# Final gating phase: the of_v addition moves from GpSimd to VectorE, masking is split into halves, and the of_v and base loads move to the ScalarE queue

A Trainium2 kernel in raw Bass, reviewed for correctness before it was run.

## The reference

~~~python
import numpy as np
import jax
import jax.numpy as jnp
def _softmax(x, axis=-1):
    return jax.nn.softmax(x, axis=axis)
def _gelu(x):
    return jax.nn.gelu(x, approximate=True)
def _silu(x):
    return jax.nn.silu(x)
def _sigmoid(x):
    return jax.nn.sigmoid(x)
def _layernorm(x, axis=-1, eps=1e-5):
    m = jnp.mean(x, axis=axis, keepdims=True)
    v = jnp.var(x, axis=axis, keepdims=True)
    return (x - m) / jnp.sqrt(v + eps)
def _scatter_add(tgt, idx, src, axis=0):
    return tgt.at[idx].add(src)
def _segment_sum(src, seg, n):
    return jax.ops.segment_sum(src, seg, n)
kernel_name = 'mk_adj_seq_d1_adj_256_0780d2'
def setup_inputs(seed: int = 0):
    np.random.seed(seed)
    _w = jnp.asarray
    def _rec_inputs():
        import jax
        import jax.numpy as jnp
        _gk = jax.random.key(seed)
        x = -9.806e-05 + 1 * jax.random.normal(jax.random.fold_in(_gk, 1), (16, 1024, 256), jnp.float32)
        _a = jax.random.bernoulli(jax.random.fold_in(_gk, 2), 0.03125, (1024, 1024))
        _a = jnp.logical_or(_a, jnp.swapaxes(_a, -1, -2))
        _a = jnp.logical_or(_a, jnp.eye(1024, dtype=bool))
        _af = _a.astype(jnp.float32)
        _af = _af * jax.random.uniform(jax.random.fold_in(_gk, 3), (1024, 1024), jnp.float32, 0.05, 0.189921)
        adj = _af
        return x, adj
    x, adj = _rec_inputs()
    def _L0_gnn_setup():
        import jax, jax.numpy as jnp
        import numpy as np
        B, C, D = (16, 128, 256)
        key = jax.random.key(seed)
        ks = jax.random.split(key, 12)
        s = 0.05
        return {'h_t': jax.random.normal(ks[0], (B, C, D), jnp.float32), 'A_a': jax.random.normal(ks[1], (C, C), jnp.float32) * s, 'A_m': jax.random.normal(ks[2], (C, C), jnp.float32) * s, 'W1': jax.random.normal(ks[3], (2 * D, D), jnp.float32) * s, 'b1': jax.random.normal(ks[4], (D,), jnp.float32) * s, 'W2': jax.random.normal(ks[5], (D, 1), jnp.float32) * s, 'b2': jax.random.normal(ks[6], (1,), jnp.float32) * s, 'Wa': jax.random.normal(ks[7], (D, D), jnp.float32) * s, 'ba': jax.random.normal(ks[8], (D,), jnp.float32) * s, 'Wm': jax.random.normal(ks[9], (D, D), jnp.float32) * s, 'bm': jax.random.normal(ks[10], (D,), jnp.float32) * s, 'beta1': jnp.float32(1.0), 'beta2': jnp.float32(1.0), 'beta3': jnp.float32(1.0)}
    _L0_gnn_all = _L0_gnn_setup()
    _L0_gnn_in = {k: v for k, v in _L0_gnn_all.items() if k in ('W1', 'b1', 'W2', 'b2', 'Wa', 'ba', 'Wm', 'bm', 'beta1', 'beta2', 'beta3', )}
    del _L0_gnn_all
    return {
        "x": x,
        "adj": adj,
        "L0_gnn_W1": _L0_gnn_in["W1"],
        "L0_gnn_b1": _L0_gnn_in["b1"],
        "L0_gnn_W2": _L0_gnn_in["W2"],
        "L0_gnn_b2": _L0_gnn_in["b2"],
        "L0_gnn_Wa": _L0_gnn_in["Wa"],
        "L0_gnn_ba": _L0_gnn_in["ba"],
        "L0_gnn_Wm": _L0_gnn_in["Wm"],
        "L0_gnn_bm": _L0_gnn_in["bm"],
        "L0_gnn_beta1": _L0_gnn_in["beta1"],
        "L0_gnn_beta2": _L0_gnn_in["beta2"],
        "L0_gnn_beta3": _L0_gnn_in["beta3"],
    }
def reference(x, adj, L0_gnn_W1, L0_gnn_b1, L0_gnn_W2, L0_gnn_b2, L0_gnn_Wa, L0_gnn_ba, L0_gnn_Wm, L0_gnn_bm, L0_gnn_beta1, L0_gnn_beta2, L0_gnn_beta3):
    import jax
    import jax.numpy as jnp
    def _L0_gnn_ref(h_t, A_a, A_m, W1, b1, W2, b2, Wa, ba, Wm, bm, beta1, beta2, beta3):
        import jax, jax.numpy as jnp
        import numpy as np
        B, C, D = (16, 128, 256)
        d = h_t.shape[-1]
        pre_u = jnp.einsum('bud,dk->buk', h_t, W1[:d])
        pre_v = jnp.einsum('bvd,dk->bvk', h_t, W1[d:])
        hidden = jax.nn.relu(pre_u[:, :, None, :] + pre_v[:, None, :, :] + b1)
        S = jax.nn.sigmoid(jnp.einsum('buvk,ko->buvo', hidden, W2)[..., 0] + b2[0])
        a_t = jnp.einsum('buv,bud->bvd', S * A_a, h_t)
        m_t = jnp.einsum('uv,bud->bvd', A_m, h_t) * h_t
        z_t = beta1 * h_t + beta2 * (jnp.einsum('bvd,de->bve', a_t, Wa) + ba) + beta3 * (jnp.einsum('bvd,de->bve', m_t, Wm) + bm)
        return z_t
    x = _L0_gnn_ref(x, adj, adj, L0_gnn_W1, L0_gnn_b1, L0_gnn_W2, L0_gnn_b2, L0_gnn_Wa, L0_gnn_ba, L0_gnn_Wm, L0_gnn_bm, L0_gnn_beta1, L0_gnn_beta2, L0_gnn_beta3)
    return x
_drawn_inputs = setup_inputs
def setup_inputs(seed=0):
    import zlib
    import numpy as np
    out = dict(_drawn_inputs(seed))
    spreads = {}
    factors = {'L0_gnn_b1': 8.0}
    for name, (base, spread) in spreads.items():
        noise = np.random.default_rng([zlib.crc32(name.encode()), seed]).standard_normal(out[name].shape)
        drawn = base * np.exp(spread * noise) if base else spread * noise
        out[name] = jnp.asarray(drawn.astype(out[name].dtype))
    for name, factor in factors.items():
        out[name] = (out[name] * factor).astype(out[name].dtype)
    return out
~~~

## The kernel before

This version passed the check below.

Parts that the change does not touch are left out, as marked.

~~~python
import concourse.bass as bass
from concourse import mybir
from contextlib import ExitStack
def gnn_edges_kernel(nc, x, adj, W1, b1, W2, b2, Wa, ba, Wm, bm, beta1, beta2, beta3, out):
    fp32 = mybir.dt.float32
    fp32r = mybir.dt.float32r
    i32 = mybir.dt.int32
    ALU = mybir.AluOpType
    ACT = mybir.ActivationFunctionType
    AX = mybir.AxisListType.X
    B, N, D = x.shape
    P = 128
    NT, DT = N // P, D // P
    BANK = 512
    HT = NT // 2
    UB = VB = 64
    ST, NJ = N // UB, N // VB
    NBLK = ST * NJ
    PAIRS = NBLK // 2
    TILES = 2
    SLOTS = TILES * P
    LEFT = NT * TILES
    PASSES = P * N // SLOTS
    HALVES = 2
    GW = 16
    NG = D // GW
    CW = D + 2
    LATE = D // 2
    EG = NG // 2
    ROW = B * D
    FAR = float(2 * N * N)
    VG = 4
    NGRP = NJ // VG
    PKS = 8
    RING_D, RING_A, RING_S = 3, 2, 4
    ACT_UNITS = (3, 3)
    rows_dram = nc.dram_tensor("rows_dram", (N, 2, HALVES, ROW), fp32, kind="Internal").ap()
    whole_dram = nc.dram_tensor("whole_dram", (N * 2, ROW), fp32, kind="Internal").ap()
    hWa_dram = nc.dram_tensor("hWa_dram", (B, N, D), fp32, kind="Internal").ap()
    base_dram = nc.dram_tensor("base_dram", (B, N, D), fp32, kind="Internal").ap()
    pick_dram = nc.dram_tensor("pick_dram", (NBLK, VB, 2 * SLOTS), fp32, kind="Internal").ap()
    linear_dram = nc.dram_tensor("linear_dram", (2, N, B), fp32, kind="Internal").ap()
    sum_dram = nc.dram_tensor("sum_dram", (N * N, B), fp32, kind="Internal").ap()
    whole_rows = whole_dram.rearrange("(n w) k -> n w k", w=2)
    ctx = ExitStack()
    with ctx:
        def sb(name, shape, dt=fp32, scope=ctx):
            return scope.enter_context(nc.sbuf_tensor(name, shape, dt))
        def pb(name, shape, scope=ctx):
            return scope.enter_context(nc.psum_tensor(name, shape, fp32))
        def sem(name):
            return ctx.enter_context(nc.semaphore(name))
# ... lines 53 to 90 left out
        def left_indices(dve, link, found, out_u, out_v, out_at, base, n):
            u_, v_, far_ = left_tmp[:, 0, 0:n], left_tmp[:, 1, 0:n], left_tmp[:, 2, 0:n]
            TS, TT, STT = nc.vector.tensor_scalar, nc.vector.tensor_tensor, nc.vector.scalar_tensor_tensor
# ... lines 94 to 101 left out
        with ExitStack() as phase:
# ... lines 103 to 119 left out
            with ExitStack() as part:
# ... lines 121 to 224 left out
                ORDER_LINKS = 38
# ... lines 226 to 231 left out
                with nc.Block() as block:
# ... lines 233 to 243 left out
                    def _(dve):
# ... lines 245 to 249 left out
                        TS, TT, STT = nc.vector.tensor_scalar, nc.vector.tensor_tensor, nc.vector.scalar_tensor_tensor
# ... lines 251 to 331 left out
            RW, RPK = 3, 4
# ... lines 333 to 404 left out
            ZROWS = N * N * B // (P * 1024)
            ZPER = ZROWS // B
            sum_fill = sum_dram.rearrange("(z p k) b -> z p (k b)", p=P, z=ZROWS)
            PER = 10
            FIRST = [2 + NJ * t // PER for t in range(NT)]
            USES = NT + 4
# ... lines 411 to 423 left out
            LAST_OF = sorted({PAIRS // 2 - 1, *(pairs_of(b)[-1] for b in range(B) if len(pairs_of(b)))})
# ... lines 425 to 428 left out
            with nc.Block() as block:
                @block.sync
                def _(sp):
# ... lines 432 to 444 left out
                    for b in range(B):
# ... lines 446 to 456 left out
                        for i in range(2):
                            sp.wait_ge(ring_free[i], USES * (b + 1))
                        sp.dma_start(base_dram[b, :, :].rearrange("(t p) d -> p t d", p=P), base[:]).then_inc(base_stored, 16)
                        if b + 2 < B:
                            load_h(b + 2)
# ... lines 462 to 473 left out
                def _(pe):
# ... lines 475 to 516 left out
                    for b in range(B):
# ... lines 518 to 539 left out
                        for i in range(DT * 2 * NT):
# ... lines 541 to 551 left out
                            if i % 2 == 0 and lo + (i - 6) // 2 - 2 in pairs:
                                index_pair(lo + (i - 6) // 2 - 2)
                            if i >= 27 and left is not None:
                                if i == 29:
                                    waits(pe, acc_taken, takes_before(pairs.stop))
# ... lines 557 to 584 left out
                @block.scalar
                def _(act):
                    def take_turned(b):
                        act.wait_ge(hT_psum, b * DT + 1)
                        nc.scalar.copy(hT[:, 0, :], wide[:, 0:N]).then_inc(hT_ready, 1)
                    def high(b, t):
                        g = b * NT + t
                        for i in range(2):
                            act.wait_ge(ring_free[i], USES * b + t + 1)
                        nc.scalar.copy(split[:, g % RW, :, 0, :], whole[:, g % RW, :, 0:D]).then_inc(high_ready, 1)
                    take_turned(0)
                    for b in range(B):
                        for t in range(NT):
                            g = b * NT + t
                            act.wait_ge(ring_full[0], USES * b + t + 1)
                            waits(act, rows_stored[g % RW], 32 * (g // RW))
                            waits(act, slot_free, g - RW + 1)
                            nc.scalar.copy(whole[:, g % RW, 0, :], ring[:, 0:CW]).then_inc(ring_free[0], 1)
                            if t >= 1:
                                high(b, t - 1)
                        high(b, NT - 1)
                        waits(act, hWa_stored, b * 16)
                        for i in range(HT):
                            act.wait_ge(ring_full[i % 2], USES * b + NT + i // 2 + 1)
                            nc.scalar.copy(hWa[:, 2 * i:2 * i + 2, :].rearrange("p t k -> p (t k)"),
                                           ring[:, i % 2 * BANK:(i % 2 + 1) * BANK]).then_inc(ring_free[i % 2], 1)
                        second = tile_at(b + 1)
                        if second is not None:
                            act.wait_ge(rank_ready, second + 1)
                            if second >= 2:
                                act.wait_ge(ranked, unit_of[(second - 1) * NJ - 1] + 1)
                            for q in range(2):
                                nc.scalar.copy(cells[second % 2][q * UB:(q + 1) * UB, :, q * VB:(q + 1) * VB],
# ... lines 618 to 621 left out
                def _(dve):
# ... lines 623 to 627 left out
                    TS, TT, STT = nc.vector.tensor_scalar, nc.vector.tensor_tensor, nc.vector.scalar_tensor_tensor
# ... lines 629 to 673 left out
                    for b in range(B):
# ... lines 675 to 728 left out
                        if second is not None:
# ... lines 730 to 732 left out
                            link(TT(here[:].rearrange("p (n w) -> p n w", w=VB), here[:].rearrange("p (n w) -> p n w", w=VB),
                                    row_start[:, second, :].rearrange("p (n a) -> p n a", a=1).broadcast_to([P, NJ, VB]), ALU.add))
                            TT(here[:], here[:], edge[second % 2][:], ALU.mult).then_inc(rank_ready, 1)
                            dve.wait_ge(rank_ready, second + 1)
# ... lines 737 to 749 left out
                        for i in range(HT):
                            dve.wait_ge(ring_full[i % 2], USES * b + NT + 2 + i // 2 + 1)
                            rows_ = base[:, 2 * i:2 * i + 2, :].rearrange("p t k -> p (t k)")
                            TT(rows_, rows_, ring[:, i % 2 * BANK:(i % 2 + 1) * BANK], ALU.add).then_inc(ring_free[i % 2], 1)
                    sum_own_mixed(B * NT - 1)
                    dve.wait_ge(acc_taken, len(LAST_OF))
                    dve.wait_ge(left_taken, NT)
                @block.gpsimd
                def _(pool):
                    for b in range(B):
# ... lines 760 to 776 left out
                        nc.gpsimd.tensor_tensor(base[:], h[b % 2][:], betas[:, 0:1].rearrange("p (a k) -> p a k", a=1)
                                                .broadcast_to([P, NT, D]), ALU.mult).then_inc(scaled, 1)
                        pool.wait_ge(scaled, b * 2 + 1)
                        nc.gpsimd.tensor_tensor(base[:], base[:],
                                                bias_row[:, 0, :].rearrange("p (a k) -> p a k", a=1).broadcast_to([P, NT, D]),
                                                ALU.add).then_inc(scaled, 1)
            finish_step(node_sems)
# ... lines 784 to 789 left out
            with ExitStack() as part:
# ... lines 791 to 795 left out
                with nc.Block() as block:
# ... lines 797 to 813 left out
                    def _(dve):
# ... lines 815 to 823 left out
                        TS, TT, STT = nc.vector.tensor_scalar, nc.vector.tensor_tensor, nc.vector.scalar_tensor_tensor
                        flat = own_abs[:].rearrange("p t b g -> p (t b) g")
                        link(TT(flat, flat, own_sign[:].rearrange("p (a g) -> p a g", a=1).broadcast_to([P, NT * B, NG]), ALU.mult))
                        link(nc.vector.tensor_reduce(own_sum[:].rearrange("p t b -> p (t b)"), flat, AX, ALU.add))
                        link(TT(own_sum[:], own_sum[:], own_both[:], ALU.add))
# ... lines 829 to 831 left out
                        for k in range(2):
                            turned_ = wide[:, k * SLOTS:(k + 1) * SLOTS].rearrange("p (t n) -> p t n", t=TILES)
                            base_ = at_u[:, k * P:(k + 1) * P].rearrange("p (a n) -> p a n", a=1).broadcast_to([P, TILES, P])
                            link_idx(TS(empty, turned_, 0.0, FAR, ALU.is_equal, ALU.mult))
                            link_idx(TT(found, turned_, base_, ALU.add))
# ... lines 837 to 870 left out
        UNITS_D = [[("e", 0), ("e", 1), ("l", 3)], [("e", 0), ("e", 1), ("l", 3)]]
        ND = sum(len(u) for u in UNITS_D)
        NA = sum(ACT_UNITS)
        LB = BANK // LATE
        TURN = ST // VG
        blocks = [(k % ST, (k - TURN * jj) // ST % NGRP * VG + jj) for k in range(ST * NGRP) for jj in range(VG)]
        n_blk = len(blocks)
        SPAN = n_blk // (LEFT + 1)
        QUARTER = ROW // 4
        LD, LA = 5, 6
        def early(rows_, b, n):
            return rows_.rearrange("p (b s k) -> p b s k", s=2, k=LATE)[:, b:b + n, 1, :]
        def late(rows_, b, n):
            return rows_.rearrange("p (b s k) -> p b s k", s=2, k=LATE)[:, b:b + n, 0, :]
        def v_loads(k, jj):
            return (k - TURN * jj) // ST + (2 if jj else 0)
        def left_step(n):
            return n // SPAN - 1, n % SPAN
        of_u_loaded = sem("of_u_loaded")
        of_v_loaded = sem("of_v_loaded")
        def load_of_v(sp, vt):
            sp.dma_start(of_v[:].rearrange("p v b -> p (v b)"), linear_dram[1, vt * P:(vt + 1) * P, :]
                         .rearrange("(a v) b -> a (v b)", a=1).broadcast_to([P, P * B])).then_inc(of_v_loaded, 16)
        with ExitStack() as phase:
            u_t = [sb(f"u_t{i}", [P, ROW], fp32r, scope=phase) for i in range(2)]
# ... lines 896 to 915 left out
            with nc.Block() as block:
                @block.sync
                def _(sp):
# ... lines 919 to 947 left out
                    for n in range(n_blk):
# ... lines 949 to 952 left out
                        if n >= VG:
                            k, jj = (n - 1) // VG + 1, (n - 1) % VG
                            if k % ST == TURN * jj and k < ST * NGRP:
                                load_v(k, jj)
                        if n % VG == 0 and n // VG + 1 < n_blk // VG:
                            load_u(n // VG + 1)
                        if n == n_blk - 2 * VG:
                            sp.dma_start(of_u[:], linear_dram[0, :, :].rearrange("(t p) b -> p t b", p=P)).then_inc(of_u_loaded, 16)
                            load_of_v(sp, 0)
                    for i in range(RING_S):
                        sp.wait_ge(scattered[i], 16 * TILES * ((n_blk - i + RING_S - 1) // RING_S))
                    sp.wait_ge(left_scattered, 16 * LEFT)
                @block.tensor
                def _(pe):
# ... lines 967 to 973 left out
                    for n in range(n_blk):
                        k = n // VG
                        pe.wait_ge(pick_loaded[n % PKS], 16 * HALVES * (n // PKS + 1))
                        if n % VG == 0 and n:
                            pe.wait_ge(u_loaded[k % 2], 16 * HALVES * (k // 2 + k % 2))
                        if k % ST == TURN * (n % VG) or k == 0:
                            waits(pe, v_loaded[n % VG], 16 * HALVES * v_loads(k, n % VG))
                        for t in range(TILES):
                            late_next = 0
                            for kind, arg in UNITS_D[t]:
# ... lines 984 to 986 left out
                                if kind == "e":
                                    for q in range(2):
                                        if n == 0 and t == 0:
                                            pe.wait_ge(first_loaded[min(2 * arg + q, 2)], 64)
                                        last = both(bank[:, q * BANK:(q + 1) * BANK], early, (2 * arg + q) * LB, n, t)
# ... lines 992 to 1002 left out
                def _(dve):
# ... lines 1004 to 1009 left out
                    def sign_mixed(out_, in_, n):
                        return nc.vector.scalar_tensor_tensor(out=out_, in0=in_[:, :, 0:GW], scalar=0.0,
                                                              in1=mixed_sign[:].rearrange("p (a k) -> p a k", a=1).broadcast_to([P, n, GW]),
                                                              op0=ALU.max, op1=ALU.mult)
                    for rows_ in (*left_rows, left_cols):
                        nc.vector.memset(rows_[:], 0.0).then_inc(left_set, 1)
                    for n in range(n_blk):
                        par = n % 2
                        waits(dve, totalled, n - 1)
                        for t in range(TILES):
                            for kind, arg in UNITS_D[t]:
                                bank = psum_d[d % RING_D]
                                dve.wait_ge(filled_d, d + 1)
                                if kind == "e":
                                    rows_ = bank[:].rearrange("p (b k) -> p b k", k=LATE)
                                    some = slice(2 * LB * arg, 2 * LB * (arg + 1))
                                    pure(group_sum[par][:, t, some, :], rows_)
                                    last = sign_mixed(mixed[par][:, t, some, :], rows_, 2 * LB)
                                else:
                                    last = lates(late_sum[par][:, t, LB * arg:LB * arg + LB], bank[:, 0:BANK].rearrange("p (b k) -> p b k", k=LATE))
# ... lines 1030 to 1033 left out
                        w, step = left_step(n)
                        if 0 <= w < LEFT and step < LD:
                            rows_, lt = left_rows[w % TILES][:], w % TILES
                            if step == 0:
                                dve.wait_ge(left_added, w + 1)
                                waits(dve, left_totalled, w // TILES)
                                waits(dve, left_d, w * LD)
                            if step < 4:
                                some = slice(step * LB, (step + 1) * LB)
                                pure(left_sum[:, lt, some, :], early(rows_, step * LB, LB))
                                sign_mixed(left_mixed[:, some, :], early(rows_, step * LB, LB), LB).then_inc(left_d, 1)
                            else:
                                dve.wait_ge(left_d, w * LD + 4)
                                lates(left_late[:, lt, 3 * LB:4 * LB], late(rows_, 3 * LB, LB))
                                nc.vector.tensor_reduce(left_sum[:, lt, :, 0], left_mixed[:], AX, ALU.add).then_inc(left_d, 1)
                @block.scalar
                def _(act):
                    a = 0
                    for n in range(n_blk):
                        par = n % 2
                        waits(act, totalled, n - 1)
                        for t in range(TILES):
                            for i in range(ACT_UNITS[t]):
                                act.wait_ge(filled_a, a + 1)
                                waits(act, drained_a, a - RING_A + 1)
                                for k in range(LB):
                                    last = nc.scalar.activation(junk[:, a % RING_A, k * LATE:(k + 1) * LATE],
# ... lines 1061 to 1064 left out
                        w, step = left_step(n)
                        if 0 <= w < LEFT and step < LA:
                            if step == 0:
                                act.wait_ge(left_added, w + 1)
                                waits(act, left_totalled, w // TILES)
                            waits(act, left_a, w * LA + step - 1)
                            for k in range(2):
                                at = 2 * step + k
# ... lines 1073 to 1076 left out
                def _(pool):
                    TT = nc.gpsimd.tensor_tensor
# ... lines 1079 to 1083 left out
                    def gather(w):
                        for rows_, at in ((left_rows[w % TILES], left_u), (left_cols, left_v)):
                            nc.gpsimd.indirect_dma_start(out=rows_[:], out_offset=None, in_=whole_dram[:, :],
                                                         in_offset=bass.IndirectOffsetOnAxis(ap=at[:, w:w + 1], axis=0),
                                                         bounds_check=2 * N - 1, oob_is_err=False).then_inc(left_gathered, 16)
# ... lines 1089 to 1095 left out
                    def signed_sum(sums):
                        link(TT(fold[:], sums.rearrange("p t b g -> p (t b) g"),
                                group_sign[:].rearrange("p (a g) -> p a g", a=1).broadcast_to([P, TILES * B, EG]), ALU.mult))
                        link(TT(four[:], fold[:, :, 0:4], fold[:, :, 4:8], ALU.add))
                        link(TT(two[:], four[:, :, 0:2], four[:, :, 2:4], ALU.add))
# ... lines 1101 to 1105 left out
                    for n in range(n_blk):
# ... lines 1107 to 1122 left out
                        w, step = left_step(n)
                        if 0 <= w < LEFT and w % TILES == TILES - 1:
                            if step == 10:
                                pool.wait_ge(left_d, LD * (w + 1))
# ... lines 1127 to 1148 left out
        with nc.If(passes > 1):
            with nc.Fori(1, passes):
# ... lines 1151 to 1157 left out
                for t in range(NT):
                    with ExitStack() as phase:
                        def mb(name, shape, dt=fp32):
                            return sb(f"m{t}_{name}", shape, dt, scope=phase)
                        adj_t, edge_m, rank_m, over_m, scan_m, cell_m = (mb(k, [P, N]) for k in ("adj", "edge", "rank", "over", "scan", "cell"))
                        counts_m, start_m = mb("counts", [P, NJ]), mb("start", [P, NJ])
                        first_m = mb("first", [P, 3])
# ... lines 1165 to 1175 left out
                        SETS, PICKED = 4, 4 + 14
                        with nc.Block() as block:
                            @block.sync
                            def _(sp):
                                sp.dma_start(adj_t[:], adj[t * P:(t + 1) * P, :]).then_inc(m_loaded, 16)
                            @block.gpsimd
                            def _(pool):
# ... lines 1183 to 1186 left out
                                for i in range(TILES):
                                    for rows_, at in ((rows_m[i], at_u_m), (cols_m[i], at_v_m)):
                                        nc.gpsimd.indirect_dma_start(out=rows_[:], out_offset=None, in_=whole_dram[:, :],
                                                                     in_offset=bass.IndirectOffsetOnAxis(ap=at[:, i:i + 1], axis=0),
                                                                     bounds_check=2 * N - 1, oob_is_err=False).then_inc(m_gathered, 16)
# ... lines 1192 to 1220 left out
                            def _(dve):
# ... lines 1222 to 1226 left out
                                TS, TT, STT = nc.vector.tensor_scalar, nc.vector.tensor_tensor, nc.vector.scalar_tensor_tensor
# ... lines 1228 to 1230 left out
                                    link(nc.vector.memset(cols_m[i][:], 0.0))
                                dve.wait_ge(m_loaded, 16)
                                link(TS(edge_m[:], adj_t[:], 0.0, None, ALU.not_equal))
                                dve.wait_ge(m_diag, 1)
                                link(nc.vector.tensor_tensor_scan(rank_m[:], restart[:], edge_m[:], 0.0, ALU.mult, ALU.add))
                                link(nc.vector.tensor_copy(counts_m[:], rank_m[:].rearrange(wide_, w=VB)[:, :, VB - 1]))
                                dve.wait_ge(m_psum, 1)
                                link(nc.vector.tensor_copy(start_m[:], one_p[:, 0:NJ]))
                                link(TT(rank_m[:].rearrange(wide_, w=VB), rank_m[:].rearrange(wide_, w=VB),
                                        start_m[:].rearrange("p (n a) -> p n a", a=1).broadcast_to([P, NJ, VB]), ALU.add))
                                link(TT(rank_m[:], rank_m[:], edge_m[:], ALU.mult))
                                link(TS(over_m[:], rank_m[:], float(SLOTS), None, ALU.is_gt))
                                link(nc.vector.tensor_tensor_scan(scan_m[:], over_m[:], over_m[:], 0.0, ALU.add, ALU.max))
                                link(nc.vector.tensor_copy(first_m[:, 2:3], scan_m[:, N - 1:N]))
                                dve.wait_ge(m_psum, 2)
                                link(nc.vector.tensor_copy(first_m[:, 0:1], left_p[:, 0:1]))
                                link(TT(first_m[:, 1:2], first_m[:, 0:1], first_m[:, 2:3], ALU.add))
                                link(TS(on_m[:], slot_row[:], first_m[:, 0:1], None, ALU.is_ge))
                                link(STT(out=cell_m[:], in0=scan_m[:], scalar=first_m[:, 0:1], in1=over_m[:], op0=ALU.add, op1=ALU.mult))
                                link(STT(out=pick_m[:], in0=slot_row[:], scalar=first_m[:, 1:2], in1=on_m[:], op0=ALU.is_lt, op1=ALU.mult))
                                dve.wait_ge(m_psum, 3)
                                link(TT(pick_v_m[:], rank_p[:].rearrange("p (v k) -> p v k", v=NT),
                                        slot_next[:].rearrange("p (a k) -> p a k", a=1).broadcast_to([P, NT, SLOTS]), ALU.is_equal))
                                dve.wait_ge(m_psum, 4)
                                link(nc.vector.tensor_copy(found_m[:].rearrange("p n a -> p (n a)"), found_p[:]))
                                left_indices(dve, link, found_m, at_u_m[:], at_v_m[:], at_m[:],
                                             left_base[:, t * TILES:(t + 1) * TILES], TILES)
                                dve.wait_ge(m_gathered, 16 * 2 * TILES)
                                for i in range(TILES):
                                    link(TT(rows_m[i][:], rows_m[i][:], cols_m[i][:], ALU.add))
                                    early_m, late_k = early(rows_m[i][:], 0, B), late(rows_m[i][:], 0, B)
                                    link(nc.vector.tensor_reduce(sums_m[:, :, 1:EG], early_m[:, :, GW:LATE].rearrange("p b (g k) -> p b g k", k=GW),
                                                                 AX, ALU.add, apply_absolute_value=True))
                                    link(STT(out=mixed_m[:], in0=early_m[:, :, 0:GW], scalar=0.0,
                                             in1=mixed_sign[:].rearrange("p (a k) -> p a k", a=1).broadcast_to([P, B, GW]),
                                             op0=ALU.max, op1=ALU.mult))
                                    link(nc.vector.tensor_reduce(sums_m[:, :, 0], mixed_m[:], AX, ALU.add))
                                    link(nc.vector.tensor_reduce(late_m[:], late_k, AX, ALU.add, apply_absolute_value=True))
                                    link(TT(sums_m[:], sums_m[:], group_sign[:].rearrange("p (a g) -> p a g", a=1).broadcast_to([P, B, EG]),
                                            ALU.mult))
                                    link(nc.vector.tensor_reduce(total_m[:, i, :], sums_m[:], AX, ALU.add))
                                    link(TT(total_m[:, i, :], total_m[:, i, :], late_m[:], ALU.add))
                        finish_step([m_loaded, m_step, m_diag, m_psum, m_gathered, m_scattered])
        work.close()
        with ExitStack() as phase:
            RAW, GM, ADJ = 2, 4, 5
            hWa_all = sb("hWa_all", [P, NT, B, D], scope=phase)
            raw = [sb(f"raw{i}", [P, P, B], scope=phase) for i in range(RAW)]
            adj_b = [sb(f"adj_b{i}", [P, P], scope=phase) for i in range(ADJ)]
            masked = [sb(f"masked{i}", [P, B, P], scope=phase) for i in range(GM)]
            z = sb("z", [P, B, D], scope=phase)
            z_psum = [pb(f"z_psum{i}", [P, BANK], scope=phase) for i in range(B // 2)]
            raw_loaded = [sem(f"raw_loaded{i}") for i in range(RAW)]
            adj_loaded = [sem(f"adj_loaded{i}") for i in range(ADJ)]
            hWa_loaded = [sem(f"hWa_loaded{i}") for i in range(NT)]
            u_ready = sem("u_ready")
            raw_added = sem("raw_added")
            gate_made = sem("gate_made")
            z_loaded = sem("z_loaded")
            gate_masked = sem("gate_masked")
            gate_used = sem("gate_used")
            z_summed = sem("z_summed")
            z_ready = sem("z_ready")
            z_stored = sem("z_stored")
            sum_uv = sum_dram.rearrange("(u v) b -> u v b", v=N)
            def step_done(eng, k):
                vt, t = divmod(k, NT)
                if k < 0:
                    return
                if t == NT - 1:
                    eng.wait_ge(z_summed, (B // 2) * (vt + 1))
                else:
                    eng.wait_ge(gate_used, (NT - 1) * vt + t + 1)
            with nc.Block() as block:
                @block.sync
                def _(sp):
                    for vt in range(NT):
                        for t in range(NT):
                            k = vt * NT + t
                            if t == 0 and vt:
                                sp.wait_ge(raw_added, k)
                                load_of_v(sp, vt)
                            waits(sp, raw_added, k - RAW + 1)
                            sp.dma_start(raw[k % RAW][:], sum_uv[t * P:(t + 1) * P, vt * P:(vt + 1) * P, :]).then_inc(raw_loaded[k % RAW], 16)
                            waits(sp, gate_masked, k - ADJ + 1)
                            sp.dma_start(adj_b[k % ADJ][:], adj[t * P:(t + 1) * P, vt * P:(vt + 1) * P]).then_inc(adj_loaded[k % ADJ], 16)
                            if vt == 0:
                                sp.dma_start(hWa_all[:, t, :, :], hWa_dram[:, t * P:(t + 1) * P, :].rearrange("b p d -> p b d")).then_inc(hWa_loaded[t], 16)
                            if t == 4:
                                waits(sp, z_stored, 16 * vt)
                                sp.dma_start(z[:], base_dram[:, vt * P:(vt + 1) * P, :].rearrange("b p d -> p b d")).then_inc(z_loaded, 16)
                @block.gpsimd
                def _(pool):
                    for vt in range(NT):
                        pool.wait_ge(of_v_loaded, 16 * (vt + 1))
                        for t in range(NT):
                            k = vt * NT + t
                            pool.wait_ge(raw_loaded[k % RAW], 16 * (k // RAW + 1))
                            step_done(pool, k - GM)
                            nc.gpsimd.tensor_tensor(masked[k % GM][:].rearrange("p b v -> p v b"), raw[k % RAW][:], of_v[:], ALU.add).then_inc(raw_added, 1)
                @block.vector
                def _(dve):
                    def finish(vt):
                        dve.wait_ge(z_loaded, 16 * (vt + 1))
                        for q in range(B // 2):
                            dve.wait_ge(z_summed, (B // 2) * vt + q + 1)
                            rows_ = z[:, 2 * q:2 * q + 2, :].rearrange("p b d -> p (b d)")
                            nc.vector.tensor_tensor(rows_, rows_, z_psum[q][:], ALU.add).then_inc(z_ready, 1)
                    dve.wait_ge(of_u_loaded, 16)
                    nc.vector.tensor_scalar(of_u[:], of_u[:], half_sign[:, 0:1], betas[:, 3:4], ALU.mult, ALU.add).then_inc(u_ready, 1)
                    for vt in range(NT):
                        for t in range(NT):
                            k = vt * NT + t
                            dve.wait_ge(adj_loaded[k % ADJ], 16 * (k // ADJ + 1))
                            dve.wait_ge(gate_made, k + 1)
                            nc.vector.tensor_tensor(masked[k % GM][:], masked[k % GM][:],
                                                    adj_b[k % ADJ][:].rearrange("p (a v) -> p a v", a=1).broadcast_to([P, B, P]),
                                                    ALU.mult).then_inc(gate_masked, 1)
                            if t == 1 and vt:
                                finish(vt - 1)
                    finish(NT - 1)
                @block.tensor
                def _(pe):
                    for vt in range(NT):
                        for t in range(NT):
                            k = vt * NT + t
                            if vt == 0:
                                pe.wait_ge(hWa_loaded[t], 16)
                            pe.wait_ge(gate_masked, k + 1)
                            for b in range(B):
                                if t == 0 and b % 2 == 0:
                                    waits(pe, z_ready, (vt - 1) * (B // 2) + b // 2 + 1)
                                last = nc.tensor.matmul(z_psum[b // 2][:, (b % 2) * D:(b % 2 + 1) * D], masked[k % GM][:, b, :],
                                                        hWa_all[:, t, b, :], start=(t == 0 and b % 2 == 0), stop=(t == NT - 1),
                                                        skip_group_check=True)
                                if t == NT - 1 and b % 2:
                                    last.then_inc(z_summed, 1)
                            if t < NT - 1:
                                last.then_inc(gate_used, 1)
                @block.scalar
                def _(act):
                    def store(vt):
                        act.wait_ge(z_ready, (B // 2) * (vt + 1))
                        act.dma_start(out[:, vt * P:(vt + 1) * P, :].rearrange("b p d -> p b d"), z[:]).then_inc(z_stored, 16)
                    act.wait_ge(u_ready, 1)
                    for vt in range(NT):
                        for t in range(NT):
                            k = vt * NT + t
                            act.wait_ge(raw_added, k + 1)
                            for b in range(B):
                                last = nc.scalar.activation(masked[k % GM][:, b, :], masked[k % GM][:, b, :], ACT.Sigmoid,
                                                            bias=of_u[:, t, b:b + 1], scale=half_sign[:, 0:1])
                            last.then_inc(gate_made, 1)
                            if t == 3 and vt:
                                store(vt - 1)
                    store(NT - 1)
                    act.wait_ge(z_stored, 16 * NT)
_INS = ['x', 'adj', 'L0_gnn_W1', 'L0_gnn_b1', 'L0_gnn_W2', 'L0_gnn_b2', 'L0_gnn_Wa', 'L0_gnn_ba', 'L0_gnn_Wm',
        'L0_gnn_bm', 'L0_gnn_beta1', 'L0_gnn_beta2', 'L0_gnn_beta3']
_OUTS = [((16, 1024, 256), 'float32')]
def kernel(**inputs):
    import numpy as _np
    import concourse.bacc as _bacc
    from concourse import mybir as _mybir
    from concourse.bass_utils import run_bass_kernel_spmd as _run
    nc = _bacc.Bacc("TRN2", target_bir_lowering=False, num_devices=1)
    arrays, args = {}, []
    for name in _INS:
        a = _np.asarray(inputs[name])
        a = _np.ascontiguousarray(a.reshape(1) if a.ndim == 0 else a)
        arrays[f"in_{name}_dram"] = a
        args.append(nc.dram_tensor(f"in_{name}_dram", a.shape, _mybir.dt.from_np(a.dtype), kind="ExternalInput").ap())
    for i, (shape, dtype) in enumerate(_OUTS):
        dt = _mybir.dt.from_np(_np.dtype(dtype))
        args.append(nc.dram_tensor(f"out_{i}_dram", shape, dt, kind="ExternalOutput").ap())
    gnn_edges_kernel(nc, *args)
    r = _run(nc, [arrays], core_ids=[0])
    got = tuple(r.results[0][f"out_{i}_dram"] for i in range(len(_OUTS)))
    return got[0]
~~~

## The change

The last phase turns stored edge sums into sigmoid gates, masks them with the adjacency and multiplies them with hWa into z. The change takes the of_v addition off GpSimd and runs it on VectorE two steps ahead of the masking. ScalarE and VectorE hand each step over in two halves of eight batches, so masking and the matmuls can start before the whole step is gated. The of_v and base loads are issued from ScalarE, which leaves the sync queue to stream `raw` and `adj_b`.

~~~diff
--- before.py
+++ after.py
@@ -1272,9 +1272,9 @@
                                     link(TT(total_m[:, i, :], total_m[:, i, :], late_m[:], ALU.add))
                         finish_step([m_loaded, m_step, m_diag, m_psum, m_gathered, m_scattered])
         work.close()
         with ExitStack() as phase:
-            RAW, GM, ADJ = 2, 4, 5
+            RAW, GM, ADJ, MASKS = 2, 4, 5, 2
             hWa_all = sb("hWa_all", [P, NT, B, D], scope=phase)
             raw = [sb(f"raw{i}", [P, P, B], scope=phase) for i in range(RAW)]
             adj_b = [sb(f"adj_b{i}", [P, P], scope=phase) for i in range(ADJ)]
             masked = [sb(f"masked{i}", [P, B, P], scope=phase) for i in range(GM)]
@@ -1306,29 +1306,14 @@
                 def _(sp):
                     for vt in range(NT):
                         for t in range(NT):
                             k = vt * NT + t
-                            if t == 0 and vt:
-                                sp.wait_ge(raw_added, k)
-                                load_of_v(sp, vt)
+                            waits(sp, gate_masked, MASKS * (k - ADJ + 1))
+                            sp.dma_start(adj_b[k % ADJ][:], adj[t * P:(t + 1) * P, vt * P:(vt + 1) * P]).then_inc(adj_loaded[k % ADJ], 16)
                             waits(sp, raw_added, k - RAW + 1)
                             sp.dma_start(raw[k % RAW][:], sum_uv[t * P:(t + 1) * P, vt * P:(vt + 1) * P, :]).then_inc(raw_loaded[k % RAW], 16)
-                            waits(sp, gate_masked, k - ADJ + 1)
-                            sp.dma_start(adj_b[k % ADJ][:], adj[t * P:(t + 1) * P, vt * P:(vt + 1) * P]).then_inc(adj_loaded[k % ADJ], 16)
                             if vt == 0:
                                 sp.dma_start(hWa_all[:, t, :, :], hWa_dram[:, t * P:(t + 1) * P, :].rearrange("b p d -> p b d")).then_inc(hWa_loaded[t], 16)
-                            if t == 4:
-                                waits(sp, z_stored, 16 * vt)
-                                sp.dma_start(z[:], base_dram[:, vt * P:(vt + 1) * P, :].rearrange("b p d -> p b d")).then_inc(z_loaded, 16)
-                @block.gpsimd
-                def _(pool):
-                    for vt in range(NT):
-                        pool.wait_ge(of_v_loaded, 16 * (vt + 1))
-                        for t in range(NT):
-                            k = vt * NT + t
-                            pool.wait_ge(raw_loaded[k % RAW], 16 * (k // RAW + 1))
-                            step_done(pool, k - GM)
-                            nc.gpsimd.tensor_tensor(masked[k % GM][:].rearrange("p b v -> p v b"), raw[k % RAW][:], of_v[:], ALU.add).then_inc(raw_added, 1)
                 @block.vector
                 def _(dve):
                     def finish(vt):
                         dve.wait_ge(z_loaded, 16 * (vt + 1))
@@ -1337,28 +1322,42 @@
                             rows_ = z[:, 2 * q:2 * q + 2, :].rearrange("p b d -> p (b d)")
                             nc.vector.tensor_tensor(rows_, rows_, z_psum[q][:], ALU.add).then_inc(z_ready, 1)
                     dve.wait_ge(of_u_loaded, 16)
                     nc.vector.tensor_scalar(of_u[:], of_u[:], half_sign[:, 0:1], betas[:, 3:4], ALU.mult, ALU.add).then_inc(u_ready, 1)
+                    def add_of_v(k):
+                        if k % NT == 0:
+                            dve.wait_ge(of_v_loaded, 16 * (k // NT + 1))
+                        dve.wait_ge(raw_loaded[k % RAW], 16 * (k // RAW + 1))
+                        step_done(dve, k - GM)
+                        nc.vector.tensor_tensor(masked[k % GM][:].rearrange("p b v -> p v b"), raw[k % RAW][:], of_v[:], ALU.add).then_inc(raw_added, 1)
+                    HB = B // MASKS
+                    for k in range(2):
+                        add_of_v(k)
                     for vt in range(NT):
                         for t in range(NT):
                             k = vt * NT + t
-                            dve.wait_ge(adj_loaded[k % ADJ], 16 * (k // ADJ + 1))
-                            dve.wait_ge(gate_made, k + 1)
-                            nc.vector.tensor_tensor(masked[k % GM][:], masked[k % GM][:],
-                                                    adj_b[k % ADJ][:].rearrange("p (a v) -> p a v", a=1).broadcast_to([P, B, P]),
-                                                    ALU.mult).then_inc(gate_masked, 1)
                             if t == 1 and vt:
                                 finish(vt - 1)
+                            if k + 2 < NT * NT:
+                                add_of_v(k + 2)
+                            dve.wait_ge(adj_loaded[k % ADJ], 16 * (k // ADJ + 1))
+                            for m in range(MASKS):
+                                rows_ = masked[k % GM][:, m * HB:(m + 1) * HB, :]
+                                dve.wait_ge(gate_made, MASKS * k + m + 1)
+                                nc.vector.tensor_tensor(rows_, rows_,
+                                                        adj_b[k % ADJ][:].rearrange("p (a v) -> p a v", a=1).broadcast_to([P, HB, P]),
+                                                        ALU.mult).then_inc(gate_masked, 1)
                     finish(NT - 1)
                 @block.tensor
                 def _(pe):
                     for vt in range(NT):
                         for t in range(NT):
                             k = vt * NT + t
                             if vt == 0:
                                 pe.wait_ge(hWa_loaded[t], 16)
-                            pe.wait_ge(gate_masked, k + 1)
                             for b in range(B):
+                                if b % (B // MASKS) == 0:
+                                    pe.wait_ge(gate_masked, MASKS * k + b * MASKS // B + 1)
                                 if t == 0 and b % 2 == 0:
                                     waits(pe, z_ready, (vt - 1) * (B // 2) + b // 2 + 1)
                                 last = nc.tensor.matmul(z_psum[b // 2][:, (b % 2) * D:(b % 2 + 1) * D], masked[k % GM][:, b, :],
                                                         hWa_all[:, t, b, :], start=(t == 0 and b % 2 == 0), stop=(t == NT - 1),
@@ -1371,19 +1370,27 @@
                 def _(act):
                     def store(vt):
                         act.wait_ge(z_ready, (B // 2) * (vt + 1))
                         act.dma_start(out[:, vt * P:(vt + 1) * P, :].rearrange("b p d -> p b d"), z[:]).then_inc(z_stored, 16)
+                    def load_base(vt):
+                        waits(act, z_stored, 16 * vt)
+                        act.dma_start(z[:], base_dram[:, vt * P:(vt + 1) * P, :].rearrange("b p d -> p b d")).then_inc(z_loaded, 16)
                     act.wait_ge(u_ready, 1)
                     for vt in range(NT):
                         for t in range(NT):
                             k = vt * NT + t
                             act.wait_ge(raw_added, k + 1)
+                            if t == NT - 1 and vt + 1 < NT:
+                                load_of_v(act, vt + 1)
                             for b in range(B):
                                 last = nc.scalar.activation(masked[k % GM][:, b, :], masked[k % GM][:, b, :], ACT.Sigmoid,
                                                             bias=of_u[:, t, b:b + 1], scale=half_sign[:, 0:1])
-                            last.then_inc(gate_made, 1)
-                            if t == 3 and vt:
+                                if (b + 1) % (B // MASKS) == 0:
+                                    last.then_inc(gate_made, 1)
+                            if t == 2 and vt:
                                 store(vt - 1)
+                            if t == 5:
+                                load_base(vt)
                     store(NT - 1)
                     act.wait_ge(z_stored, 16 * NT)
 _INS = ['x', 'adj', 'L0_gnn_W1', 'L0_gnn_b1', 'L0_gnn_W2', 'L0_gnn_b2', 'L0_gnn_Wa', 'L0_gnn_ba', 'L0_gnn_Wm',
         'L0_gnn_bm', 'L0_gnn_beta1', 'L0_gnn_beta2', 'L0_gnn_beta3']
~~~

## The check

The check is the build for the chip, then a run in the instruction-level simulator with its race detector on. The run must end, and the outputs must be finite and agree with the reference within bounds. The ways it can end:

A. it passes
B. a data race: two accesses to the same memory (SBUF, PSUM or DRAM) that nothing orders, a PSUM bank conflict among them
C. a semaphore race: a wait that different increments can meet, or an increment or clear that is not ordered with a wait and can change what the wait sees
D. deadlock or hang: instructions wait on each other for ever, whether the build finds the cycle, the simulator stops, or the run times out
E. NaN or inf turns up in an output or on the way
F. wrong values: finite, but they differ from the reference by more than the check allows
G. a read of memory that was never written or still holds another tile's data, or an access out of bounds
H. the build refuses the kernel: no space, an operand or instruction that the hardware rules do not allow, or a check of the builder such as low-precision accumulation
I. the chip stops the program with an error

## The review, before the run

Steps are numbered k = 8·vt + t, from 0 to 63. The blocks before this one are unchanged, and reusing SBUF between phases already relied on their ordering.

**`masked` ring, GM = 4.** VectorE writes slot k % 4 in `add_of_v(k)`, ScalarE gates it in place, VectorE masks it, and PE reads it.
- ScalarE waits `raw_added >= k + 1`. Only VectorE increments that semaphore, once per add and in order.
- The mask waits `MASKS * k + m + 1` on `gate_made`. ScalarE increments it after b = 7 and b = 15, so the values are 2k+1 and 2k+2.
- PE waits `MASKS * k + b * MASKS // B + 1`, which is 2k+1 at b = 0 and 2k+2 at b = 8. The halves are disjoint ranges of b, so overlapped work touches different bytes.
- Reuse: `add_of_v(k + 2)` calls `step_done(dve, k - 2)`. That waits for the last matmul of the slot's old user, through `gate_used` or, at t = 7, all eight `z_summed`.

**`raw`, two slots.** The load of k waits `raw_added >= k - 1`, so add k-2 has finished reading. At most one unconsumed load is outstanding on each `raw_loaded` semaphore.

**`adj_b`, five slots.** The load waits `gate_masked >= 2(k - 4)`, which is both halves of step k-5. The factor MASKS is applied here too.

**`of_v`, one buffer.** ScalarE reloads it at t = 7 after `raw_added >= 8(vt + 1)`, so every add of that vt is done. The next add waits `of_v_loaded` at 16(vt + 2). The first 16 come from the earlier sync load, and VectorE consumes them before any ScalarE load can be issued.

**`z`.** `load_base(vt)` waits `z_stored` at 16·vt, so the previous store has finished reading. The Trainium skill's page "DMA: Bandwidth & Descriptors" says sharing a queue does not order two DMAs, and that wait orders these two. `finish` waits `z_loaded`, and `store` waits for all eight `z_ready`.

**Least trusted place: the circular waits among VectorE, ScalarE and PE near a vt boundary.** Take vt = 1.
- VectorE in iteration 6 runs `add_of_v(8)`, which needs of_v for vt = 1. ScalarE issues that load at step 7 after `raw_added >= 8`. Add 7 ran in VectorE iteration 5, and ScalarE never waits for a mask, so it gets there.
- In iteration 8, `add_of_v(10)` needs matmul 6, which is already masked.
- In iteration 9, `finish(0)` comes first. It needs matmul 7, masked in iteration 7, and the base load that ScalarE issued at step 5.
- `add_of_v(11)` then needs `z_summed >= 8`, already met.
- PE at step 8 needs `z_ready` from that `finish`. The first add that depends on matmul 8 is `add_of_v(12)` in iteration 10, after it.
- ScalarE's `store(0)` at step 10 comes after its activations. It waits only for iteration 9's `finish`, which precedes mask 9. Step 10's input was added in iteration 8.
- Sync needs mask k-5 and add k-2 before it loads raw k, which VectorE wants in iteration k-2. Those happened in iterations k-5 and k-4.

At the start, adds 0 and 1 need raw 0 and 1, which load without a wait. At the end, `k + 2 < NT * NT` stops the adds at 63, and `finish(7)` has its base from step 61.

**PSUM.** The eight `z_psum` tensors take one bank each. `finish` reads bank q after its last matmul, and PE restarts it only after `z_ready`. `start` is set only on the even b at t = 0, so the odd half of the bank overwrites cleared bits, as the Trainium skill's page "PSUM — Partial Sum Buffer" describes.

**Shapes and numerics.** The add keeps its operands and fp32 arithmetic on a new engine. Its strided output view covers all of [P, B, P], so nothing unwritten is read. The mask broadcasts `adj_b` to [P, HB, P], matching `rows_`. All operands start at partition 0, and SBUF use is unchanged.

**DRAM.** `base_dram` and `linear_dram` are written in earlier phases. Only the engine that issues the later reads changes.

Chances: A 93%, B 2%, C 1%, D 2%, E 0.3%, F 0.7%, G 0.3%, H 0.5%, I 0.2%.

Forecast: A.

## The result

The version passed the check. It also gave the right result on a Trainium2 chip.

## Which parts matter

Each of these was run through the same check:

- the change without its part at lines 1310 to 1330 (from `if t == 0 and vt:`) of the kernel before: failed with a data race ("RaceCondition: Single-core race (core 0) / WRITE(masked0) without proper synchronization with prior op WRITE(masked0) which is DVE instruction #4661, but this WRITE is only synchronized with DVE instructions through #4659. / Prior Instruction I-46202 : DVE TensorTensor wait:S[raw_loaded0]>=16 out=[dt.float32@masked0_set:[[2048, 128], [1, 128], [128, 16]]] in=[dt.float32@raw0_set:[[2048, 128], [1, 2048]], dt.float32@of_v_set:[[2048, 128], [1, 2048]]] op=AluOpType.add  update:S[raw_added]++1")
- the change without its part at lines 1341 to 1351 (from `for vt in range(NT):`) of the kernel before: deadlocked ("DeadlockException: Deadlock detected! / simulate(): machine quiescent with 53 timeline(s) still parked — deadlock: /   core 0 I-45720: parked on SemWait { wait: SyncWait { sync_type: semaphore, id: 224, ant_name: Some("raw_added"), wait_mode: sem_ge_imm, wait_value: Some(1), wait_reg: None }, receive_overhead_ns: 0 }")

## Why

The version passes because each handover in the last phase has one producer, a wait scaled to the new increment count, and an order of issue without a cycle. Steps are k = 8·vt + t.

**One writer per addition.** After the change only `add_of_v` writes the sum into `masked[k % GM]` and increments `raw_added`. The first left-out run restored lines 1310 to 1330, so the GpSimd addition ran beside the VectorE one, and it failed with a data race on masked0. The prior write it names has `wait:S[raw_loaded0]>=16` and writes masked0. That is VectorE's addition for k = 0, since 16 means k // RAW = 0 and raw0 means k is even. The later write is not printed. It could be GpSimd's own addition.

**One addition that exists.** The second left-out run restored the old VectorE loop, while the GpSimd block stayed removed. In code order, ScalarE at step 0 waits `act.wait_ge(raw_added, k + 1)`, and sync at k = 2 waits `waits(sp, raw_added, k - RAW + 1)`, both for 1. The park on `raw_added` at 1 shows that the left-out part also took the inserted additions with it. No instruction was left to increment the semaphore. The message does not say which of the two waiters I-45720 is.

**Halved handover.** ScalarE increments `gate_made` after b = 7 and b = 15. VectorE waits `MASKS * k + m + 1`, and PE waits `MASKS * k + b * MASKS // B + 1`. Sync uses `MASKS * (k - ADJ + 1)` before reusing `adj_b`. Without the factor there, a slot could be reloaded while a mask still reads it (not run by itself). The first left-out run did restore the unscaled line, but it stopped at masked0 first, so it does not show this.

**Reuse of `masked`.** VectorE adds two steps ahead, so `add_of_v(k + 2)` waits for matmul k-2, which was masked two iterations earlier. A lead of four would wait for matmul k, whose mask stands later in the same iteration, and would deadlock (not run).

**Place of `finish`.** In VectorE's order, `finish(0)` stands in iteration 9 and `add_of_v(12)` in iteration 10. That addition waits for matmul 8, and PE's step 8 waits for `z_ready` from `finish(0)`. If `finish` stood after the addition in iteration 10, VectorE would wait for PE and PE for the later VectorE instruction (not run).

**Place of the loads on ScalarE.** `load_of_v(act, vt + 1)` is issued at t = 7, after `raw_added` has reached 8(vt + 1), so all readers of the old `of_v` are done. Issued at the next t = 0 behind that step's `raw_added` wait, it would need `add_of_v(8)`, which itself waits for the load (not run). `store(vt - 1)` stands at t = 2 and `load_base(vt)` at t = 5. The opposite order would make ScalarE wait for a store queued behind it (not run).

The pass shows that this version ran to its end in the simulator with no race reported and with outputs within the bounds. The two left-out runs settle that the removal and the new additions belong together. They do not test the finer placements or whether the change is faster.

## On a chip

The version gave the right result on a Trainium2 chip, though a correct result there does not show that every timing is safe. One hazard to look for on a chip is a stale read between consecutive VectorE instructions, which the Trainium skill's page "VectorE: DVE Perf Modes" reports on silicon when no semaphore separates them. In the code, VectorE's addition and its mask of one slot are separated by ScalarE's gate and the `gate_made` wait, and the additions and masks issued next to each other touch different slots or halves.

## The review in hindsight

The forecast was right. The deciding step was treating the vt boundary as the place of least trust and walking iterations 6 to 10 with numbers, above all that "The first add that depends on matmul 8 is `add_of_v(12)` in iteration 10, after it." Its remark that "Only VectorE increments that semaphore" names a property that the first left-out run took away.

One sentence is too broad: "ScalarE never waits for a mask, so it gets there." It holds for direct waits, since ScalarE has no wait on `gate_masked`, but ScalarE does wait for masks indirectly. In the worked case `raw_added >= 8` needs add 7, which waits for matmul 3 and stands behind mask 4 in VectorE's order; those masks need only ScalarE steps up to 4, so no cycle arises. For vt of 1 or more, `store(vt - 1)` at t = 2 waits for `z_ready`, which depends on matmul 8·vt - 1 and so on its mask. The argument survives because that `finish` is in iteration 8·vt + 1, ahead of iteration 8·vt + 6, where the next `of_v` is needed. The review's later line on `store(0)` covers the missing dependency.

## What to carry to other kernels

When work moves from one engine to another, check that the old producer is gone and the new one is present: keeping both gave a data race here, and having neither gave a wait that no instruction could meet. When a handover is split into parts, rescale every wait on its semaphore, those of DMA queues that recycle buffers included. When an engine both produces ahead and finishes earlier work, list its instructions in order around the outer loop's boundary and check that none waits on something enabled only by a later one.
